# A change to a kernel

A Trainium2 kernel in Tile for eight cores. Each change is traced through the code before it is run; then its result is given, and at the end why.

## The inputs

From the reference program:

~~~python
kernel_name = 'mk_decoder_postln_d1_seqx_r4_97d4a1'
~~~

The reference program's inputs, by name, type and shape, before any split over the cores:

~~~text
x: bfloat16 [32, 128, 1024]
ctx_4096: bfloat16 [32, 128, 1024]
L0_attn_wq: bfloat16 [1024, 1024]
L0_attn_wk: bfloat16 [256, 1024]
L0_attn_wv: bfloat16 [256, 1024]
L0_attn_wo: bfloat16 [1024, 1024]
L0_xattn_weight: bfloat16 [128, 128, 3]
L0_ffn_A: bfloat16 [8, 16, 1024]
L0_ffn_B: bfloat16 [8, 1024, 16]
L0_ffn_Wr: bfloat16 [8, 1024]
L0_ffn_br: bfloat16 [8]
~~~

## The kernel

This version passes the check below.

~~~python
import math
import ml_dtypes
import numpy as np
from concourse import bass, mybir
from concourse.libnrt import PhysicalAddress, logical_to_physical_core_id
from concourse.kernels.custom_comms.operand import get_peer_info
B8 = ("core_a", "core_b", "hbm")
BF = mybir.dt.bfloat16
F32 = mybir.dt.float32
I32 = mybir.dt.int32
ACT = mybir.ActivationFunctionType
ALU = mybir.AluOpType
AX = mybir.AxisListType
ENG = mybir.EngineType
NB = 4
D = 1024
LN_EPS = 1e-5
COS_EPS = 1e-8
SCALE = 1.0 / math.sqrt(32.0)
HUGE = 3e38
SAFE = 1e18
G_BUFS = 14
def input_shard_spec():
    return {"x": (B8, None, None), "ctx_4096": (B8, None, None)}
def phys_of(logical):
    return PhysicalAddress.from_phys(logical_to_physical_core_id(logical))
def host_tables():
    ident = np.eye(128, dtype=np.float32)
    rot = np.zeros((128, 128), np.float32)
    for h in range(4):
        for d in range(16):
            rot[h * 32 + d, h * 32 + d + 16] = -1.0
            rot[h * 32 + d + 16, h * 32 + d] = 1.0
    up = np.arange(128)[None, :] >= np.arange(128)[:, None]
    mask_qk = np.where(up.T, HUGE, -HUGE).astype(np.float32)
    onehot = np.zeros((128, 64), np.float32)
    onehot[:, 31] = 1.0
    ones = np.ones((128, 128), np.float32)
    bf = np.concatenate([ident, rot.T, rot, mask_qk, ones, onehot], axis=1)
    inv = 1.0 / 10000.0 ** (np.arange(0, 32, 2, dtype=np.float32) / 32)
    fr = np.arange(128, dtype=np.float32)[:, None] * inv[None, :]
    emb = np.concatenate([fr, fr], axis=-1).T
    cs = np.concatenate([np.tile(np.cos(emb), (4, 1)), np.tile(np.sin(emb), (4, 1))], axis=1)
    return np.ascontiguousarray(bf.astype(ml_dtypes.bfloat16)), np.ascontiguousarray(cs.astype(np.float32))
def kernel(tc, ins, outs):
    nc = tc.nc
    x, ctx = ins["x"], ins["ctx_4096"]
    wq, wk, wv, wo = (ins["L0_attn_w" + s] for s in "qkvo")
    xw = ins["L0_xattn_weight"]
    fA, fB, fW, fb = (ins["L0_ffn_" + s] for s in ("A", "B", "Wr", "br"))
    out = outs[0]
    nc.scalar.preload_act_table_set("natural_log_exp_and_others")
    bf_np, cs_np = host_tables()
    bf_dram = nc.inline_tensor(bf_np, name="tab_bf")
    cs_dram = nc.inline_tensor(cs_np, name="tab_cs")
    with (
        tc.sbuf_pool(name="keep", bufs=1) as keep,
        tc.sbuf_pool(name="work", bufs=1) as work,
        tc.sbuf_pool(name="tiny", bufs=8) as tiny,
        tc.tile_pool(name="dram", bufs=1, space=bass.MemoryType.DRAM) as dram,
        tc.psum_pool(name="ps", bufs=1) as ps,
    ):
        replay = []
        def small(name):
            return ps.tile([128, 512], F32, tag="ol" if replay else "y", bufs=2 if replay else 4, name=name)
        def smallb(name):
            return ps.tile([128, 8, 128], BF, tag="y", bufs=4, name=name)
        def side(name, dtype=F32):
            return ps.tile([128, 512] if dtype == F32 else [128, 8, 128], dtype, tag="ol", bufs=2, name=name)
        def bank(name):
            return ps.tile([128, 512], F32, tag="sc", bufs=2, name=name)
        gath = [dram.tile([7, 128, D], BF, name=f"gath{b}") for b in range(NB)]
        wr16 = dram.tile([16, D], BF, name="wr16")
        rnd = dram.tile([NB * D + 1], F32, name="rnd")
        simd = dram.tile([2, NB * D + 4], BF, name="simd")
        x_sb = keep.tile([128, NB, D], BF, name="x_sb")
        xT = keep.tile([128, 8, 512], BF, name="xT")
        wkT = keep.tile([128, 8, 256], BF, name="wkT")
        wvT = keep.tile([128, 8, 256], BF, name="wvT")
        wqT = keep.tile([128, 8, 2, 4, 128], BF, name="wqT")
        woT = keep.tile([128, 2, 4, D], BF, name="woT")
        kT = keep.tile([128, 2, 2, 512], BF, name="kT")
        V = keep.tile([128, NB, 256], BF, name="V")
        t1 = keep.tile([128, 2, 4, 512], BF, name="t1")
        t2 = keep.tile([128, 2, 4, 512], BF, name="t2")
        attnT = keep.tile([128, 2, 4, 512], BF, name="attnT")
        S = keep.tile([128, 3, NB, D], BF, name="S")
        AT = keep.tile([128, 8, 144], BF, name="AT")
        Bt = keep.tile([128, 128, 8], BF, name="Bt")
        Wc = keep.tile([128, 3, 128], BF, name="Wc")
        brow = keep.tile([1, 8], BF, name="brow")
        tb = keep.tile([128, 704], BF, name="tb")
        cs = keep.tile([128, 256], F32, name="cs")
        minus_half = keep.tile([128, 1], F32, name="minus_half")
        acc = keep.tile([128, NB, 12], F32, name="acc")
        flags = [keep.tile([1, 1], I32, name=f"flag{g}") for g in range(2)]
        x1 = [keep.tile([128, D], BF, name=f"x1_{b}") for b in range(NB)]
        x2 = [keep.tile([128, D], BF, name=f"x2_{b}") for b in range(NB)]
        ot = [keep.tile([128, D], BF, name=f"ot_{b}") for b in range(NB)]
        loT = [keep.tile([128, 128], BF, name=f"loT_{b}") for b in range(NB)]
        ident, rotT, rot, mask_qk, ones = (tb[:, i * 128:(i + 1) * 128] for i in range(5))
        onehot = tb[:, 640:704]
        cosb = cs[:, 0:128].unsqueeze(1).to_broadcast([128, 4, 128])
        sinb = cs[:, 128:256].unsqueeze(1).to_broadcast([128, 4, 128])
        def v4(ap):
            return ap.rearrange("p (b s) -> p b s", b=4)
        def bsl(b):
            return slice(b * 128, (b + 1) * 128)
        junk = keep.tile([128, 512], BF, name="junk")
        nc.vector.memset(junk[:], 0.0)
        nc.vector.memset(minus_half[:], -0.5)
        nc.sync.dma_start(out=tb[:, 0:128], in_=bf_dram[:, 0:128])
        for b in range(NB):
            nc.sync.dma_start(out=x_sb[:, b, :], in_=x[b, :, :])
        p = ps.tile([128, 512], F32, tag="ol", bufs=2, name="warm")
        for _ in range(9):
            nc.tensor.matmul(p[:], junk[:, 0:128], junk[:], start=True, stop=True)
        for c in range(2):
            nc.sync.dma_start_transpose(wkT[:, :, bsl(c)], wk[bsl(c), :])
        wq_parts = []
        def load_wq(c):
            for r in range(4):
                t = work.tile([128, D], BF, tag="g", bufs=G_BUFS, name="wqn")
                nc.sync.dma_start_transpose(t[:].rearrange("p (i o) -> p i o", i=8), wq[bsl(c * 4 + r), :])
                wq_parts.append(t)
        nc.sync.dma_start(out=cs[:], in_=cs_dram[:, :])
        nc.sync.dma_start(out=tb[:, 128:704], in_=bf_dram[:, 128:704])
        load_wq(0)
        for c in range(2):
            nc.sync.dma_start_transpose(wvT[:, :, bsl(c)], wv[bsl(c), :])
        e = [work.tile([128, D], BF, tag="g", bufs=G_BUFS, name=f"cx{b}") for b in range(NB)]
        for b in range(NB):
            nc.sync.dma_start(out=e[b][:], in_=ctx[b, :, :])
        load_wq(1)
        for t in range(8):
            nc.sync.dma_start_transpose(woT[:, :, :, bsl(t)].rearrange("p c r o -> p (c r) o"), wo[bsl(t), :])
        xwn = work.tile([128, 128, 3], BF, name="xwn")
        nc.sync.dma_start(out=xwn[:], in_=xw[:, :, :])
        nc.sync.dma_start(out=brow[:], in_=fb[:].unsqueeze(0))
        for i in range(2):
            nc.sync.dma_start(out=wr16[i * 8:(i + 1) * 8, :], in_=fW[:, :])
        bn = work.tile([128, 8, 8, 16], BF, name="bn")
        nc.sync.dma_start(out=bn[:].rearrange("p h o r -> p h (o r)"),
                          in_=fB[:, :, :].rearrange("h (p o) r -> p h (o r)", o=8))
        nc.sync.dma_start_transpose(AT[:, :, 0:128], fA[:, :, :].rearrange("h r d -> (h r) d"))
        nc.sync.dma_start_transpose(AT[:, :, 128:144], wr16[:, :])
        for b in range(NB):
            p = smallb("xp")
            for i in range(8):
                nc.tensor.transpose(p[:, i, :], x_sb[:, b, bsl(i)], ident)
            (nc.scalar.copy if b % 2 else nc.vector.tensor_copy)(xT[:, :, bsl(b)], p[:])
        kps = []
        for c in range(2):
            p = small("kp")
            for i in range(8):
                nc.tensor.matmul(p[:], wkT[:, i, bsl(c)], xT[:, i, :], start=(i == 0), stop=(i == 7))
            kc = work.tile([128, 512], BF, tag="kc", bufs=2, name="kc")
            ks = work.tile([128, 512], BF, tag="ks", bufs=2, name="ks")
            nc.vector.tensor_mul(v4(kc[:]), v4(p[:]), cosb)
            nc.vector.tensor_mul(v4(ks[:]), v4(p[:]), sinb)
            kps.append((kc, ks))
        for c in range(2):
            kc, ks = kps[c]
            p1, p2 = small("k1"), small("k2")
            nc.tensor.matmul(p1[:], ident, kc[:], start=True, stop=False)
            nc.tensor.matmul(p1[:], rotT, ks[:], start=False, stop=True)
            nc.scalar.copy(kT[:, 0, c, :], p1[:])
            nc.tensor.matmul(p2[:], rot, kc[:], start=True, stop=False)
            nc.tensor.matmul(p2[:], ident, ks[:], start=False, stop=True)
            nc.scalar.copy(kT[:, 1, c, :], p2[:])
        def v_proj(b):
            p = small("vp")
            for i in range(8):
                nc.tensor.matmul(p[:, 0:256], xT[:, i, bsl(b)], wvT[:, i, :], start=(i == 0), stop=(i == 7))
            nc.scalar.copy(V[:, b, :], p[:, 0:256])
        def keep_warm(n):
            p = ps.tile([128, 512], F32, tag="ol", bufs=2, name="warm")
            for _ in range(n):
                nc.tensor.matmul(p[:], junk[:, 0:128], junk[:], start=True, stop=True)
        def q_proj(c, g):
            p = small("qp")
            for i in range(8):
                nc.tensor.matmul(p[:], wqT[:, i, c, g, :], xT[:, i, :], start=(i == 0), stop=(i == 7))
            nc.vector.tensor_mul(v4(t1[:, c, g, :]), v4(p[:]), cosb)
            nc.vector.tensor_mul(v4(t2[:, c, g, :]), v4(p[:]), sinb)
        def q_perm(c):
            for r in range(4):
                nc.vector.tensor_copy(wqT[:, :, c, :, r * 32:(r + 1) * 32],
                                      wq_parts[c * 4 + r][:].rearrange("p (i g d) -> p i g d", i=8, g=4))
        q_perm(0)
        for g in range(4):
            q_proj(0, g)
        probs = {}
        def att_scores(c, b, h):
            P = work.tile([128, 2, 4, 128], BF, tag="P", bufs=4, name="P")
            for j in range(2):
                r = h * 2 + j
                rs = slice(r * 32, (r + 1) * 32)
                sc = bank("sc")
                for v, t in ((0, t1), (1, t2)):
                    nc.tensor.matmul(v4(sc[:]), kT[rs, v, c, bsl(b)], t[rs, c, :, bsl(b)], start=(v == 0), stop=(v == 1))
                i = c * 4 + r
                nc.scalar.activation(P[:, j].rearrange("p g q -> p (g q)"), sc[:], ACT.Exp, scale=SCALE,
                                     accum_out=acc[:, b, i:i + 1])
                nc.gpsimd.affine_select(out=P[:, j], in_=P[:, j], pattern=[[0, 4], [1, 128]], compare_op=ALU.is_ge,
                                        fill=0.0, base=0, channel_multiplier=-1)
            probs[c, b, h] = P
        def att_values(c, b, h):
            P = probs.pop((c, b, h))
            ol = ps.tile([128, 2, 2, 128], F32, tag="ol", bufs=2, name="ol")
            for u in (1, 0):
                for j in range(2):
                    hv = (c * 4 + h * 2 + j) * 32
                    lhs = ones[:, 0:32] if u else V[:, b, hv:hv + 32]
                    for g in range(4):
                        nc.tensor.matmul(ol[g * 32:(g + 1) * 32, u, j, :], lhs, P[:, j, g, :],
                                         start=True, stop=True)
            lr = work.tile([128, 2, 128], F32, tag="lr", bufs=2, name="lr")
            nc.scalar.activation(lr[:], ol[:, 1], ACT.Ln)
            rr = work.tile([128, 2, 128], F32, tag="rr", bufs=2, name="rr")
            nc.scalar.activation(rr[:], lr[:], ACT.Exp, scale=-1.0, accum_out=acc[:, b, 8 + c * 2 + h:9 + c * 2 + h])
            nc.vector.tensor_mul(attnT[:, c, h * 2:h * 2 + 2, bsl(b)], ol[:, 0], rr[:])
        def attention_true_max(c, b):
            bs = bsl(b)
            ol = bank("olm")
            for r in range(4):
                rs = slice(r * 32, (r + 1) * 32)
                hv = (c * 4 + r) * 32
                s = side("sm")
                for g in range(4):
                    for v, t in ((0, t1), (1, t2)):
                        nc.tensor.matmul(s[:, bsl(g)], t[rs, c, g, bs], kT[rs, v, c, bs], start=(v == 0), stop=(v == 1))
                sm = work.tile([128, 4, 128], F32, tag="sm", name="sm")
                nc.vector.tensor_tensor(sm[:], v4(s[:]), mask_qk.unsqueeze(1).to_broadcast([128, 4, 128]), ALU.min)
                m = tiny.tile([128, 4], F32, tag="m", name="m")
                nc.vector.tensor_reduce(m[:], sm[:], axis=AX.X, op=ALU.max)
                nm = tiny.tile([128, 4], F32, tag="nmx", name="nmx")
                nc.vector.tensor_scalar(nm[:], m[:], -SCALE, None, ALU.mult)
                pm = work.tile([128, 4, 128], BF, tag="P", bufs=4, name="pm")
                z = tiny.tile([128, 4], F32, tag="zx", name="zx")
                for g in range(4):
                    nc.scalar.activation(pm[:, g, :], sm[:, g, :], ACT.Exp, bias=nm[:, g:g + 1], scale=SCALE,
                                         accum_out=z[:, g:g + 1])
                rz = tiny.tile([128, 4], F32, tag="rzx", name="rzx")
                nc.vector.reciprocal(rz[:], z[:])
                nc.vector.tensor_mul(pm[:], pm[:], rz[:].unsqueeze(2).to_broadcast([128, 4, 128]))
                pt = side("pt", BF)
                for g in range(4):
                    nc.tensor.transpose(pt[:, g, :], pm[:, g, :], ident)
                pts = work.tile([128, 512], BF, tag="ks", bufs=2, name="pts")
                nc.vector.tensor_copy(v4(pts[:]), pt[:, 0:4, :])
                for g in range(4):
                    nc.tensor.matmul(ol[g * 32:(g + 1) * 32, bsl(r)], V[:, b, hv:hv + 32], pts[:, bsl(g)],
                                     start=True, stop=True)
            nc.vector.tensor_copy(attnT[:, c, :, bs], v4(ol[:]))
        live = {}
        def stats(key, h):
            d = live[key]
            if "st" not in d:
                d["st"] = tiny.tile([128, 2, 6], F32, tag="st", name="st")
            nc.vector.bn_stats(d["st"][:, h, :], d["y"][h][:])
        def norm_scale(key):
            d = live[key]
            mv = tiny.tile([128, 2], F32, tag="mv", name="mv")
            nc.vector.bn_aggr(mv[:], d["st"][:])
            rs = tiny.tile([128, 1], F32, tag="rs", name="rs")
            lv = tiny.tile([128, 1], F32, tag="lv", name="lv")
            nc.vector.tensor_scalar(lv[:], mv[:, 1:2], LN_EPS, None, ALU.add)
            nc.gpsimd.tensor_tensor(rs[:], lv[:], minus_half[:], ALU.pow)
            d["mv"], d["rs"] = mv, rs
        def norm_apply(key, dst):
            d = live.pop(key)
            mv, rs, y = d["mv"], d["rs"], d["y"]
            nb = tiny.tile([128, 1], F32, tag="nb", name="nb")
            nc.vector.tensor_scalar(nb[:], mv[:, 0:1], rs[:], -1.0, ALU.mult, ALU.mult)
            nc.vector.tensor_scalar(dst[:, 0:512], y[0][:], mv[:, 0:1], rs[:], ALU.subtract, ALU.mult)
            nc.scalar.activation(dst[:, 512:1024], y[1][:], ACT.Identity, bias=nb[:], scale=rs[:])
        def stage_a(b, step):
            key = ("A", b)
            if step in "xy":
                h = "xy".index(step)
                d = live.setdefault(key, {"y": []})
                if h == 1:
                    stats(key, 0)
                if len(d["y"]) == h:
                    d["y"].append(small("y1"))
                y = d["y"][h]
                hs = slice(h * 512, (h + 1) * 512)
                nc.tensor.matmul(y[:], ident, x_sb[:, b, hs], start=True, stop=False)
                for i in range(8):
                    nc.tensor.matmul(y[:], attnT[:, i // 4, i % 4, bsl(b)], woT[:, i // 4, i % 4, hs],
                                     start=False, stop=(i == 7))
            elif step == "m":
                stats(key, 1)
                norm_scale(key)
            else:
                norm_apply(key, x1[b])
        def stage_b(b, step):
            key = ("B", b)
            if step == "x":
                if key not in live:
                    y = [small("y2a"), small("y2b")]
                    g = [work.tile([128, D], BF, tag="g", bufs=G_BUFS, name=f"g{k}") for k in range(3)]
                    live[key] = {"y": y, "g": g}
                y, g = live[key]["y"], live[key]["g"]
                nc.vector.tensor_mul(g[1][:], x1[b][:], S[:, 1, b, :])
                for h in range(2):
                    hs = slice(h * 512, (h + 1) * 512)
                    nc.tensor.matmul(y[h][:], ident, x1[b][:, hs], start=True, stop=False)
                for h in range(2):
                    hs = slice(h * 512, (h + 1) * 512)
                    nc.tensor.matmul(y[h][:], Wc[:, 1, :], g[1][:, hs], start=False, stop=False)
                for k in (0, 2):
                    nc.vector.tensor_mul(g[k][:], x1[b][:], S[:, k, b, :])
            elif step == "y":
                y, g = live[key]["y"], live[key]["g"]
                for h in range(2):
                    a0 = 1 if h == 0 else 0
                    a1 = 512 if h == 0 else 511
                    nc.tensor.matmul(y[h][:, a0:512], Wc[:, 0, :], g[0][:, h * 512 + a0 - 1:h * 512 + 511],
                                     start=False, stop=False)
                    nc.tensor.matmul(y[h][:, 0:a1], Wc[:, 2, :], g[2][:, h * 512 + 1:h * 512 + 1 + a1],
                                     start=False, stop=True)
            elif step == "m":
                stats(key, 0)
                stats(key, 1)
                norm_scale(key)
            else:
                norm_apply(key, x2[b])
        def stage_c(b, step):
            key = ("C", b)
            if step == "x":
                p = side("x2p", BF)
                for i in range(8):
                    nc.tensor.transpose(p[:, i, :], x2[b][:, bsl(i)], ident)
                if key not in live:
                    live[key] = work.tile([128, D], BF, tag="g", bufs=G_BUFS, name="x2T")
                x2T = live[key]
                nc.vector.tensor_copy(x2T[:].rearrange("p (i s) -> p i s", i=8), p[:])
            elif step == "y":
                x2T = live[key]
                f = side("f1")
                for i in range(8):
                    nc.tensor.matmul(f[:, 0:136], x2T[:, bsl(i)], AT[:, i, 0:136], start=(i == 0), stop=False)
                nc.tensor.matmul(f[:, 128:136], ones[0:1, :], brow[:], start=False, stop=True)
                nm = tiny.tile([128, 1], F32, tag="nm", name="nm")
                nc.vector.tensor_reduce(nm[:], f[:, 128:136], axis=AX.X, op=ALU.max, negate=True)
                ex = tiny.tile([128, 8], F32, tag="ex", name="ex")
                z = tiny.tile([128, 1], F32, tag="z", name="z")
                nc.scalar.activation(ex[:], f[:, 128:136], ACT.Exp, bias=nm[:], accum_out=z[:])
                live[key] = f, ex, z
            else:
                f, ex, z = live.pop(key)
                rz = tiny.tile([128, 1], F32, tag="rz", name="rz")
                nc.vector.reciprocal(rz[:], z[:])
                sx = tiny.tile([128, 8], F32, tag="sx", name="sx")
                nc.vector.tensor_scalar(sx[:], ex[:], rz[:], 16.0, ALU.mult, ALU.mult)
                lo_ = work.tile([128, 8, 16], BF, tag="lo", bufs=2, name="lo")
                nc.vector.tensor_mul(lo_[:], f[:, 0:128].rearrange("p (h r) -> p h r", h=8),
                                     sx[:].unsqueeze(2).to_broadcast([128, 8, 16]))
                p = side("lop", BF)
                nc.tensor.transpose(p[:, 0, :], lo_[:].rearrange("p h r -> p (h r)"), ident)
                nc.vector.tensor_copy(loT[b][:], p[:, 0, :])
        def stage_e(b, step):
            key = ("E", b)
            if step == "x":
                if key not in live:
                    live[key] = {"y": [small("y3a"), small("y3b")] if b == NB - 1 else [bank("y3a"), bank("y3b")]}
                y = live[key]["y"]
                for h in range(2):
                    hs = slice(h * 512, (h + 1) * 512)
                    nc.tensor.matmul(y[h][:], ident, x2[b][:, hs], start=True, stop=False)
                for h in range(2):
                    hs = slice(h * 512, (h + 1) * 512)
                    nc.tensor.matmul(y[h][:], loT[b][:], Bt[:].rearrange("p a b -> p (a b)")[:, hs],
                                     start=False, stop=True)
            elif step == "m":
                stats(key, 0)
                stats(key, 1)
                norm_scale(key)
            else:
                norm_apply(key, ot[b])
        def guard(group):
            n = NB // 2
            lm = tiny.tile([128, 1], F32, tag="lm", name="lm")
            nc.vector.tensor_reduce(lm[:], acc[:, group * n:(group + 1) * n, :], axis=AX.XY, op=ALU.max)
            bad = tiny.tile([128, 1], BF, tag="bad", name="bad")
            nc.vector.tensor_scalar(bad[:], lm[:], SAFE, None, ALU.is_gt)
            pf = ps.tile([128, 512], F32, tag="ol", bufs=2, name="pf")
            nc.tensor.matmul(pf[0:1, 0:1], ones[:, 0:1], bad[:], start=True, stop=True)
            nc.vector.tensor_copy(flags[group][:], pf[0:1, 0:1])
        prods = []
        def products(b):
            e2 = work.tile([128, D], BF, tag="g", bufs=G_BUFS, name="e2")
            ed = work.tile([128, D], BF, tag="g", bufs=G_BUFS, name="ed")
            prods.append((e2, ed))
            nc.scalar.activation(e2[:], e[b][:], ACT.Square)
            nc.vector.memset(ed[:, 0:1], 0.0)
            nc.vector.tensor_mul(ed[:, 1:D], e[b][:, 1:D], e[b][:, 0:D - 1])
        sims = {}
        def column_sums():
            pss = sims["pss"] = small("pss")
            for j in range(2):
                for q in range(8):
                    for b in range(NB):
                        nc.tensor.matmul(pss[b * 32:(b + 1) * 32, j * 128:(j + 1) * 128], onehot[:, 31 - q:63 - q],
                                         prods[b][j][:, bsl(q)], start=(q == 0 and j == 0), stop=(q == 7),
                                         skip_group_check=True)
        def similarities():
            pss = sims["pss"]
            ss = work.tile([128, 256], F32, name="ss")
            nc.vector.tensor_copy(ss[:], pss[:, 0:256])
            lg = work.tile([128, 128], F32, name="lg")
            nc.vector.tensor_scalar(lg[:], ss[:, 0:128], COS_EPS * COS_EPS, None, ALU.max)
            nc.scalar.activation(lg[:], lg[:], ACT.Ln)
            rn = work.tile([128, 128], F32, name="rn")
            nc.scalar.activation(rn[:], lg[:], ACT.Exp, scale=-0.5)
            rns = work.tile([128, 128], F32, name="rns")
            nc.gpsimd.memset(rns[:], 0.0)
            zz = work.tile([1, 2], F32, name="zz")
            nc.gpsimd.memset(zz[:], 0.0)
            zb = work.tile([1, 8], BF, name="zb")
            nc.gpsimd.memset(zb[:], 0.0)
            nc.sync.dma_start(out=rnd[0:1].unsqueeze(0), in_=zz[:, 0:1])
            nc.sync.dma_start(out=simd[:, 0:1].rearrange("j o -> o j"), in_=zb[:, 0:2])
            nc.sync.dma_start(out=simd[:, NB * D + 1:NB * D + 4].unsqueeze(0),
                              in_=zb[:, 0:6].rearrange("o (j f) -> o j f", j=2))
            def flat(t, off, b):
                return t[off + b * D:off + (b + 1) * D].rearrange("(q t) -> q t", t=128)
            for b in range(NB):
                nc.sync.dma_start(out=flat(rnd, 1, b), in_=rn[b * 32:b * 32 + 8, :])
            for b in range(NB):
                nc.sync.dma_start(out=rns[b * 32:b * 32 + 8, :], in_=flat(rnd, 0, b))
            sim = work.tile([128, 2, 128], BF, name="sim")
            tmp = work.tile([128, 2, 128], F32, name="tmp")
            nc.gpsimd.tensor_mul(tmp[:, 1, :], ss[:, 0:128], rn[:])
            nc.gpsimd.tensor_mul(sim[:, 1, :], tmp[:, 1, :], rn[:])
            nc.gpsimd.tensor_mul(tmp[:, 0, :], ss[:, 128:256], rn[:])
            nc.gpsimd.tensor_mul(sim[:, 0, :], tmp[:, 0, :], rns[:])
            for b in range(NB):
                nc.sync.dma_start(out=simd[:, 1 + b * D:1 + (b + 1) * D].rearrange("j (q t) -> q j t", t=128),
                                  in_=sim[b * 32:b * 32 + 8])
            for k in (1, 0, 2):
                lo = 0
                for j in range(3):
                    hi = next((c for c in range(128) if (3 * c + k) // 128 > j), 128)
                    off = 2 - k + (1 if j == 2 else 0)
                    src = simd[j % 2, off:off + NB * D]
                    nc.sync.dma_start(out=S[lo:hi, k, :, :].rearrange("p b f -> p (b f)"),
                                      in_=src.partition_broadcast(hi - lo))
                    lo = hi
        def small_weights():
            bn2 = work.tile([128, 8, 8, 16], BF, name="bn2")
            nc.vector.tensor_copy(bn2[:], bn[:].rearrange("p h o r -> p o h r"))
            p = smallb("bp")
            for i in range(8):
                nc.tensor.transpose(p[:, i, :], bn2[:, i].rearrange("p h r -> p (h r)"), ident)
            nc.scalar.copy(Bt[:].rearrange("p a b -> p b a"), p[:])
            p = smallb("xwp")
            for k in range(3):
                nc.tensor.transpose(p[:, k, :], xwn[:, :, k], ident)
            nc.scalar.copy(Wc[:], p[:, 0:3, :])
        done = []
        def run(text):
            for t in text.split():
                done.append(t)
                kind, n = t[0], int(t[1])
                if kind in "SP":
                    (att_scores if kind == "S" else att_values)(n, int(t[2]), "ab".index(t[3]))
                elif kind in "ABCE":
                    {"A": stage_a, "B": stage_b, "C": stage_c, "E": stage_e}[kind](n, t[2])
                elif kind == "Q":
                    q_proj(1, n)
                elif kind == "Y":
                    column_sums()
                elif kind == "G":
                    guard(n)
                elif kind == "T":
                    similarities()
                elif kind == "W":
                    small_weights()
                elif kind == "V":
                    v_proj(n)
                elif kind == "H":
                    tc.mark_branch_hint_location(f"row_max{n}", "LikelyTaken")
                elif kind == "J":
                    keep_warm(n)
        q_perm(1)
        for b in range(NB):
            products(b)
        with tc.collective(replica_groups=[list(range(8))], shared_outs=[t[:] for t in gath], sems=4) as cc:
            def finish(b):
                for arm in tc.SwitchCoreId(engines=[ENG.Pool, ENG.SP], n=128):
                    r = arm.logical % 8
                    if r == 0:
                        if b == 0:
                            cc.wait_entry_barrier(synchronizes=[t[:] for t in gath])
                        ov = out[:, :, :].rearrange("(r b) p f -> b r p f", b=NB)
                        nc.sync.dma_start(out=ov[b, 0], in_=ot[b][:])
                        inc = 0
                        for q in range(1, 8):
                            peer = get_peer_info(phys_of(arm.logical + q), arm.pa)
                            inc += peer.peer_dma_mask.bit_count()
                        cc.wait_inc(cc.sems[b], inc, acquire=[gath[b][:]])
                        nc.sync.dma_start(out=ov[b, 1:8], in_=gath[b][:])
                    else:
                        peer = get_peer_info(arm.pa, phys_of(arm.logical - r))
                        cc.remote_dma(gath[b][r - 1], ot[b][:], remote_sem=cc.sems[b],
                                      pid=peer.peer_pid, routing_id=peer.peer_routing_id,
                                      dma_engine_mask=peer.peer_dma_mask)
            def check_sums(group):
                fv = nc.values_load(flags[group][0:1, 0:1], min_val=0, max_val=128)
                with tc.If(fv > 0, preferred_fallthrough_block=True, label=f"row_max{group}"):
                    batches = range(group * NB // 2, (group + 1) * NB // 2)
                    for b in batches:
                        for c in range(2):
                            attention_true_max(c, b)
                    replay.append(True)
                    run(" ".join(sorted((t for t in done if t[0] in "ABCE" and int(t[1]) in batches), key=lambda t: (t[1], t[0]))))
                    replay.pop()
            with tc.manual_schedule(engines={ENG.PE, ENG.Activation}):
                run("S00a V0 V1 S00b V2 V3 P00a S01a Q0 P00b S01b Q1 P01a Y0 T0 S02a Q2 P01b Q3 P02a S10a W0 H0 S10b J2 P10a S02b J2 P10b "
                    "S11a A0x P02b S11b A0y P11a S12a A0m P11b S12b A1x A0n P12a S03a A1y P12b B0x S03b A1m "
                    "P03a B0y S13a A2x A1n B0m P03b S13b A2y B0n P13a B1x A2m C0x P13b B1y A2n A3x B1m C0y A3y B1n "
                    "A3m C0z G0 B2x A3n E0x B2y E0m E0n")
                check_sums(0)
                run("H1")
                finish(0)
                run("C1x B2m C1y G1 B3x C1z B2n B3y E1x C2x B3m E1m C2y E1n B3n")
                finish(1)
                run("C2z")
                check_sums(1)
                run("C3x E2x C3y E2m C3z E2n")
                finish(2)
                run("E3x E3m E3n")
                finish(3)
~~~

## The check

Each version is built for the chip and then run in the instruction-level simulator with its race detector on. The run must end, and the outputs must be finite and agree with the reference within bounds. A version can fail by a data race, a semaphore race, a deadlock, NaN or inf, wrong values, a read of memory that it has not written, or a refusal by the build. The simulator fills memory that was never written with NaN and refuses most reads of bytes that still belong to an earlier tile. Tile gives a tile its slot at its first write; tiles of one tag take their slots in the order in which the code first writes them, while other ready work may be reordered; a deadlock over slots is found when the kernel is built.

## Change 1, to the kernel above

~~~diff
--- before.py
+++ after.py
@@ -20,6 +20,8 @@
 HUGE = 3e38
 SAFE = 1e18
 G_BUFS = 14
+HALVES = ((0, 0, 512), (1, 0, 512))
+QUARTERS = ((0, 0, 256), (0, 256, 256), (1, 0, 256), (1, 256, 256))
 def input_shard_spec():
     return {"x": (B8, None, None), "ctx_4096": (B8, None, None)}
 def phys_of(logical):
@@ -69,7 +71,8 @@
             return ps.tile([128, 512] if dtype == F32 else [128, 8, 128], dtype, tag="ol", bufs=2, name=name)
         def bank(name):
             return ps.tile([128, 512], F32, tag="sc", bufs=2, name=name)
-        gath = [dram.tile([7, 128, D], BF, name=f"gath{b}") for b in range(NB)]
+        gath = [dram.tile([7, 128, D], BF, name=f"gath{b}") for b in range(NB - 1)]
+        tails = [dram.tile([7, 128, D // 2], BF, name=f"tail{h}") for h in range(2)]
         wr16 = dram.tile([16, D], BF, name="wr16")
         rnd = dram.tile([NB * D + 1], F32, name="rnd")
         simd = dram.tile([2, NB * D + 4], BF, name="simd")
@@ -93,7 +96,7 @@
         cs = keep.tile([128, 256], F32, name="cs")
         minus_half = keep.tile([128, 1], F32, name="minus_half")
         acc = keep.tile([128, NB, 12], F32, name="acc")
-        flags = [keep.tile([1, 1], I32, name=f"flag{g}") for g in range(2)]
+        flag = keep.tile([1, 1], I32, name="flag")
         x1 = [keep.tile([128, D], BF, name=f"x1_{b}") for b in range(NB)]
         x2 = [keep.tile([128, D], BF, name=f"x2_{b}") for b in range(NB)]
         ot = [keep.tile([128, D], BF, name=f"ot_{b}") for b in range(NB)]
@@ -261,20 +264,24 @@
             nc.vector.bn_stats(d["st"][:, h, :], d["y"][h][:])
         def norm_scale(key):
             d = live[key]
-            mv = tiny.tile([128, 2], F32, tag="mv", name="mv")
-            nc.vector.bn_aggr(mv[:], d["st"][:])
-            rs = tiny.tile([128, 1], F32, tag="rs", name="rs")
+            if "mv" not in d:
+                d["mv"] = tiny.tile([128, 2], F32, tag="mv", name="mv")
+                d["rs"] = tiny.tile([128, 1], F32, tag="rs", name="rs")
+            nc.vector.bn_aggr(d["mv"][:], d["st"][:])
             lv = tiny.tile([128, 1], F32, tag="lv", name="lv")
-            nc.vector.tensor_scalar(lv[:], mv[:, 1:2], LN_EPS, None, ALU.add)
-            nc.gpsimd.tensor_tensor(rs[:], lv[:], minus_half[:], ALU.pow)
-            d["mv"], d["rs"] = mv, rs
-        def norm_apply(key, dst):
+            nc.vector.tensor_scalar(lv[:], d["mv"][:, 1:2], LN_EPS, None, ALU.add)
+            nc.gpsimd.tensor_tensor(d["rs"][:], lv[:], minus_half[:], ALU.pow)
+        def norm_apply(key, dst, cuts=HALVES):
             d = live.pop(key)
             mv, rs, y = d["mv"], d["rs"], d["y"]
             nb = tiny.tile([128, 1], F32, tag="nb", name="nb")
             nc.vector.tensor_scalar(nb[:], mv[:, 0:1], rs[:], -1.0, ALU.mult, ALU.mult)
-            nc.vector.tensor_scalar(dst[:, 0:512], y[0][:], mv[:, 0:1], rs[:], ALU.subtract, ALU.mult)
-            nc.scalar.activation(dst[:, 512:1024], y[1][:], ACT.Identity, bias=nb[:], scale=rs[:])
+            for k, (h, c0, n) in enumerate(cuts):
+                src, to = y[h][:, c0:c0 + n], dst[:, h * 512 + c0:h * 512 + c0 + n]
+                if k % 2 == 0:
+                    nc.vector.tensor_scalar(to, src, mv[:, 0:1], rs[:], ALU.subtract, ALU.mult)
+                else:
+                    nc.scalar.activation(to, src, ACT.Identity, bias=nb[:], scale=rs[:])
         def stage_a(b, step):
             key = ("A", b)
             if step in "xy":
@@ -379,16 +386,15 @@
                 stats(key, 1)
                 norm_scale(key)
             else:
-                norm_apply(key, ot[b])
-        def guard(group):
-            n = NB // 2
+                norm_apply(key, ot[b], cuts=QUARTERS if b == NB - 1 else HALVES)
+        def guard():
             lm = tiny.tile([128, 1], F32, tag="lm", name="lm")
-            nc.vector.tensor_reduce(lm[:], acc[:, group * n:(group + 1) * n, :], axis=AX.XY, op=ALU.max)
+            nc.vector.tensor_reduce(lm[:], acc[:], axis=AX.XY, op=ALU.max)
             bad = tiny.tile([128, 1], BF, tag="bad", name="bad")
             nc.vector.tensor_scalar(bad[:], lm[:], SAFE, None, ALU.is_gt)
             pf = ps.tile([128, 512], F32, tag="ol", bufs=2, name="pf")
             nc.tensor.matmul(pf[0:1, 0:1], ones[:, 0:1], bad[:], start=True, stop=True)
-            nc.vector.tensor_copy(flags[group][:], pf[0:1, 0:1])
+            nc.vector.tensor_copy(flag[:], pf[0:1, 0:1])
         prods = []
         def products(b):
             e2 = work.tile([128, D], BF, tag="g", bufs=G_BUFS, name="e2")
@@ -474,7 +480,7 @@
                 elif kind == "Y":
                     column_sums()
                 elif kind == "G":
-                    guard(n)
+                    guard()
                 elif kind == "T":
                     similarities()
                 elif kind == "W":
@@ -482,55 +488,56 @@
                 elif kind == "V":
                     v_proj(n)
                 elif kind == "H":
-                    tc.mark_branch_hint_location(f"row_max{n}", "LikelyTaken")
+                    tc.mark_branch_hint_location("row_max", "LikelyTaken")
                 elif kind == "J":
                     keep_warm(n)
         q_perm(1)
         for b in range(NB):
             products(b)
-        with tc.collective(replica_groups=[list(range(8))], shared_outs=[t[:] for t in gath], sems=4) as cc:
+        with tc.collective(replica_groups=[list(range(8))], shared_outs=[t[:] for t in gath + tails], sems=5) as cc:
             def finish(b):
+                parts = [(b, 0, gath[b])] if b < NB - 1 else [(b, 0, tails[0]), (b + 1, 512, tails[1])]
                 for arm in tc.SwitchCoreId(engines=[ENG.Pool, ENG.SP], n=128):
                     r = arm.logical % 8
                     if r == 0:
                         if b == 0:
-                            cc.wait_entry_barrier(synchronizes=[t[:] for t in gath])
+                            cc.wait_entry_barrier(synchronizes=[t[:] for t in gath + tails])
                         ov = out[:, :, :].rearrange("(r b) p f -> b r p f", b=NB)
-                        nc.sync.dma_start(out=ov[b, 0], in_=ot[b][:])
+                        for _, lo, g in parts:
+                            hi = lo + D // len(parts)
+                            nc.sync.dma_start(out=ov[b, 0, :, lo:hi], in_=ot[b][:, lo:hi])
                         inc = 0
                         for q in range(1, 8):
                             peer = get_peer_info(phys_of(arm.logical + q), arm.pa)
                             inc += peer.peer_dma_mask.bit_count()
-                        cc.wait_inc(cc.sems[b], inc, acquire=[gath[b][:]])
-                        nc.sync.dma_start(out=ov[b, 1:8], in_=gath[b][:])
+                        for k, lo, g in parts:
+                            cc.wait_inc(cc.sems[k], inc, acquire=[g[:]])
+                            nc.sync.dma_start(out=ov[b, 1:8, :, lo:lo + D // len(parts)], in_=g[:])
                     else:
                         peer = get_peer_info(arm.pa, phys_of(arm.logical - r))
-                        cc.remote_dma(gath[b][r - 1], ot[b][:], remote_sem=cc.sems[b],
-                                      pid=peer.peer_pid, routing_id=peer.peer_routing_id,
-                                      dma_engine_mask=peer.peer_dma_mask)
-            def check_sums(group):
-                fv = nc.values_load(flags[group][0:1, 0:1], min_val=0, max_val=128)
-                with tc.If(fv > 0, preferred_fallthrough_block=True, label=f"row_max{group}"):
-                    batches = range(group * NB // 2, (group + 1) * NB // 2)
-                    for b in batches:
+                        for k, lo, g in parts:
+                            cc.remote_dma(g[r - 1], ot[b][:, lo:lo + D // len(parts)], remote_sem=cc.sems[k],
+                                          pid=peer.peer_pid, routing_id=peer.peer_routing_id,
+                                          dma_engine_mask=peer.peer_dma_mask)
+            def check_sums():
+                fv = nc.values_load(flag[0:1, 0:1], min_val=0, max_val=128)
+                with tc.If(fv > 0, preferred_fallthrough_block=True, label="row_max"):
+                    for b in range(NB):
                         for c in range(2):
                             attention_true_max(c, b)
                     replay.append(True)
-                    run(" ".join(sorted((t for t in done if t[0] in "ABCE" and int(t[1]) in batches), key=lambda t: (t[1], t[0]))))
+                    run(" ".join(sorted((t for t in done if t[0] in "ABCE"), key=lambda t: (t[1], t[0]))))
                     replay.pop()
             with tc.manual_schedule(engines={ENG.PE, ENG.Activation}):
                 run("S00a V0 V1 S00b V2 V3 P00a S01a Q0 P00b S01b Q1 P01a Y0 T0 S02a Q2 P01b Q3 P02a S10a W0 H0 S10b J2 P10a S02b J2 P10b "
                     "S11a A0x P02b S11b A0y P11a S12a A0m P11b S12b A1x A0n P12a S03a A1y P12b B0x S03b A1m "
-                    "P03a B0y S13a A2x A1n B0m P03b S13b A2y B0n P13a B1x A2m C0x P13b B1y A2n A3x B1m C0y A3y B1n "
-                    "A3m C0z G0 B2x A3n E0x B2y E0m E0n")
-                check_sums(0)
-                run("H1")
+                    "P03a S13a A2x A1n B0y P03b S13b B0m A2y B0n P13a B1x A2m C0x P13b B1y A2n G0 A3x B1m C0y A3y B1n C0z A3m")
+                check_sums()
+                run("B2x E0x A3n B2y E0m C1x B2m E0n")
                 finish(0)
-                run("C1x B2m C1y G1 B3x C1z B2n B3y E1x C2x B3m E1m C2y E1n B3n")
+                run("C1y J2 B3x C1z B2n J2 B3y E1x J2 C2x E1m B3m J2 C2y E1n")
                 finish(1)
-                run("C2z")
-                check_sums(1)
-                run("C3x E2x C3y E2m C3z E2n")
+                run("B3n J3 C2z C3x J2 E2x C3y E2m J3 C3z E2n")
                 finish(2)
                 run("E3x E3m E3n")
                 finish(3)
~~~

### Trace

1. The hunks, in order.
 - Constants `HALVES` and `QUARTERS` are added as (half, column, width) triples.
 - `gath` shrinks to three DRAM tiles, and `tails` adds two of [7,128,512].
 - `flags` becomes one `flag`.
 - `norm_scale` keeps `mv` and `rs` in `live` and reuses them if present.
 - `norm_apply` takes `cuts`: even pieces go to VectorE, odd pieces to ScalarE.
 - `stage_e` uses quarters for b=3.
 - `guard` reduces all of `acc` at once.
 - The hint label becomes "row_max".
 - The collective has five semaphores, and `finish` works over `parts`.
 - `check_sums` is one block replaying every batch.
 - The run strings change: B0y, G0, B2x and E0x move, and more J tokens touch tag "ol".

2. DRAM and semaphores. For b=0,1,2 `parts` is `[(b, 0, gath[b])]`, giving indices 0, 1, 2 with width 1024. For b=3 it is (3,0,tails[0]) and (4,512,tails[1]), width 512. The largest index is 4 and `sems=5`. `gath[3]` is never indexed, because the conditional expression evaluates only the chosen arm. Is the count still right? Each sender issues one `remote_dma` per part on that part's own semaphore with the same mask, and the receiver waits for `inc`, the sum of seven bit counts, on each. No semaphore carries two transfers, so an early increment of one half cannot satisfy the other's wait. That matches the Trainium skill's DMA page, which asks for one semaphore per transfer in flight.

3. Shapes. `g[r - 1]` is [128,512] and `ot[3][:, lo:lo+512]` is [128,512]. `ov[3, 1:8, :, lo:lo+512]` is [7,128,512], as is `g[:]`. The local store writes columns 0:512 and 512:1024. Together all 1024 columns are written once. The entry barrier and `shared_outs` both name `gath + tails`, so the new tiles are covered before any remote write.

4. Quartered norm, b=3. Pieces: k=0 VectorE y[0][0:256]; k=1 ScalarE y[0][256:512]; k=2 VectorE y[1][0:256]; k=3 ScalarE y[1][256:512]. Destinations are 0:256, 256:512, 512:768, 768:1024, all disjoint. Do VectorE and ScalarE collide in one bank? The Trainium skill's PSUM page says two engines on one bank and quadrant collide, reads included, so disjoint columns do not help. Tile, however, serializes any same-bank pair of two engines within a tensor, and y[0] is one tile in one bank. Thus k=1 waits for k=0, and k=3 for k=2. VectorE needs nothing from ScalarE there, so no cycle follows. The operands `mv`, `rs`, `nb` are [128,1] scalars in SBUF, legal for both engines.

5. Tag "y", four slots, with the moved B0y. A0 holds s0,s1; A1 holds s2,s3; A0n precedes B0x, so B0 takes s0,s1. A2x then needs s2, released by A1n, which is written after A2x. Can PE block itself? A1n needs A1m's statistics, from PE work before A2x. On ScalarE, A1n follows the exponentials of S13a, also before A2x. B0y now stands behind A2x, and nothing in A1n needs B0y. VectorE may have B0's three products ahead, but those wait only on `x1[0]` and `S`. Closed.

6. Tag "y" further on. A2y takes s3 after A1n. B1x takes B0's pair, with B0n written before. A3x and A3y take A2's pair after A2n. B2x, after the check, takes B1's pair, B1n being before. B3x takes A3's pair after A3n. E3x takes B2's pair after B2n. No tile waits for a release behind it on PE beyond the case of step 5.

7. Tag "ol", two slots. At C1y, `f` stays live until C1z reads it. J2 uses the other slot, whose `x2p` was copied out before C1y's matmuls could start. C1z's `lop` then takes a slot after `warm`, which no one reads. The same holds for C2y, J3, C2z and for C3y, J3, C3z: one live `f`, one circulating slot. G0's `pf` follows P13b and C0x, whose readers on VectorE and ScalarE depend on earlier PE work only. Tag "sc": E0x, E1x and E2x each come after the previous pair's `n` step.

8. Data order in the new strings. C1x needs `x2[1]` (B1n, earlier). C2x needs B2n, C3x needs B3n, and both precede. E1x follows C1z, E2x follows C2z, E3x follows C3z. Each `finish(b)` follows E`b`n: E0n, E1n, E2n, E3n.

9. Guard. G0 now reads all of `acc`. Are all columns written by then? The string holds S00a through S13b and all sixteen P tokens, the last being P13b, before G0. Columns 0..7 come from scores and 8..11 from `8 + c*2 + h`. No unwritten column is read, and no batch escapes the test. `flag` is written by `guard` before `values_load`.

10. Replay. At the check `done` holds A0, A1, A2 complete, A3x, A3y, A3m, complete B0 and B1, and C0x,y,z. A3n is still ahead, so `live["A",3]` exists. Does replay leave A3n with stale or branch-only tiles? A3x finds `len(d["y"])` equal to 2 and rewrites the same PSUM tiles with `start=True`. `stats` reuses `st`, and `if "mv" not in d` makes `norm_scale` rewrite the same `mv` and `rs`. A3n then reads tiles valid whether the branch was taken or not. Without that guard line the un-taken path would read unwritten tiles.

11. Replay slots. A3 allocates no PSUM tile there. A0, B0, A1, B1, A2 each take two "ol" slots and finish at their `n` step before the next. C0 takes `x2p`, `f`, `lop`, with only `f` held. `attention_true_max` uses "sc" and "ol", with no "sc" tile open because E0x moved behind the check. For "mv", A3's tile plus five replayed ones is six of eight. Missing B2 and E0 are harmless, since they run afterwards on the corrected `x1[2]` and `x2[0]`.

12. Hints and cross-core waits. The single "row_max" hint at H0 is written before the `tc.If` of that label, and the string H1 is gone. Core 0's Pool may wait in `finish` while later `pow` work queues, but senders depend on nothing from core 0 after the entry barrier, so no cross-core cycle forms. SBUF shrinks by one flag; PSUM stays at 4+2+2 banks.

13. Weighing. No fault survives. The riskiest new access is the same-bank pair of reads in E3n, closed by Tile's per-bank ordering. Next is A3 open across the branch, closed by `if "mv" not in d`. What remains uncertain is the collective's handling of a fifth semaphore, whose lines are not printed. The forecast is a pass.

Verdict before the run: it passes the check (chance of passing: 86 in 100).

### Result

The version passed the check.

## Why change 1 passed

A near version read memory that it had not written, or went out of bounds:

~~~text
concourse.bass_interp.WorkerFailure: Worker process crashed during simulation: 1 (exit code 1), 2 (exit code 1), 3 (exit code 1), 4 (exit code 1), 5 (exit code 1), 6 (exit code 1), 7 (exit code 1), 8 (exit code 1)
Worker 1 raised RuntimeError: Attempt to read data for sbuf tensor mv_2712 (id: 433) accessed memory that's potentially conflicting with
- mv_1229 (line 267, id: 147)
(The other workers' errors are in this exception's `
~~~

From that version to this one:

~~~diff
--- before.py
+++ after.py
@@ -265,11 +265,11 @@
         def norm_scale(key):
             d = live[key]
-            mv = tiny.tile([128, 2], F32, tag="mv", name="mv")
-            nc.vector.bn_aggr(mv[:], d["st"][:])
-            rs = tiny.tile([128, 1], F32, tag="rs", name="rs")
+            if "mv" not in d:
+                d["mv"] = tiny.tile([128, 2], F32, tag="mv", name="mv")
+                d["rs"] = tiny.tile([128, 1], F32, tag="rs", name="rs")
+            nc.vector.bn_aggr(d["mv"][:], d["st"][:])
             lv = tiny.tile([128, 1], F32, tag="lv", name="lv")
-            nc.vector.tensor_scalar(lv[:], mv[:, 1:2], LN_EPS, None, ALU.add)
-            nc.gpsimd.tensor_tensor(rs[:], lv[:], minus_half[:], ALU.pow)
-            d["mv"], d["rs"] = mv, rs
+            nc.vector.tensor_scalar(lv[:], d["mv"][:, 1:2], LN_EPS, None, ALU.add)
+            nc.gpsimd.tensor_tensor(d["rs"][:], lv[:], minus_half[:], ALU.pow)
         def norm_apply(key, dst, cuts=HALVES):
             d = live.pop(key)
~~~

The place most easily broken is batch 3's first norm, left open across the runtime branch. `A3m` is the last token before `check_sums()`, while `A3n` comes after it, in "B2x E0x A3n". The replay inside `tc.If(fv > 0, ...)` reruns `A3x A3y A3m` and not `A3n`. Python traces the body whether or not the branch is taken, so any tile stored in `live` there is what `A3n` will use.

The line that keeps this right is `if "mv" not in d:`. The replayed `norm_scale` writes again into the `mv` and `rs` that the first `A3m` wrote. The PSUM tiles and `st` have like guards, `if len(d["y"]) == h` and `if "st" not in d`.

The near version made new tiles on every call and ended with `d["mv"], d["rs"] = mv, rs`. With the branch untaken nothing writes the new tile. The message reports a read of `mv_2712` whose memory may belong to `mv_1229`; the reader is likely `A3n`, since the message names no instruction. The deciding rule is the checker's refusal to read bytes still held by an earlier tile, from the message.

The earlier passing kernel had the rebinding lines too. There each check replayed only its own two batches, and every norm of those had reached its `n` step first.

On a chip. No chip run of this version is shown, and a pass in the simulator leaves that open.

The trace in hindsight. The forecast was right. Step 10 decided it, naming the guard and what its absence does, though step 13 ranked that second.

Step 2, "No semaphore carries two transfers": seven senders increment each of core 0's semaphores. Safety rests on `inc` being the sum over all seven.

Step 7, "E0x, E1x and E2x each come after the previous pair's `n` step": E0x has no previous pair. The tiles written before it in tag "sc" are the score banks, freed by their Exp reads, and then the branch's `olm` tiles, freed by their copies into `attnT`. E1x and E2x do follow E0n and E1n.

Step 12, "Core 0's Pool may wait in `finish`": `cc.wait_inc` by default executes nothing and holds no engine. The later store reading the acquired tile waits.

The pass settles step 13's doubt about the fifth semaphore, in the simulator.

To carry over. When a change leaves a computation open across a runtime branch whose body replays its earlier steps, check that every tile the later step reads is the one written before the branch, not one allocated inside it.
